# A change to a kernel

A Trainium2 kernel in raw Bass. Each change is traced through the code before it is run; then its result is given, and at the end why.

## The inputs

From the reference program:

~~~python
kernel_name = 'mk_decoder_postln_d2_seqx_r4_b2a90a'
~~~

The reference program's inputs, by name, type and shape:

~~~text
x: float32 [4, 512, 256]
ctx_1024: float32 [4, 64, 256]
mask_Bx1xSxS2_bf0: bool [4, 1, 512, 64]
L0_attn_W_qkv: float32 [256, 768]
L0_attn_b_qkv: float32 [768]
L0_attn_W_out: float32 [256, 256]
L0_attn_b_out: float32 [256]
L0_xattn_Wq: float32 [256, 256]
L0_xattn_bq: float32 [256]
L0_xattn_Wk: float32 [256, 256]
L0_xattn_bk: float32 [256]
L0_xattn_Wv: float32 [256, 256]
L0_xattn_bv: float32 [256]
L0_xattn_Wo: float32 [256, 256]
L0_xattn_bo: float32 [256]
L0_ffn_routing_W: float32 [8, 256]
L0_ffn_expert_bias: float32 [8]
L0_ffn_sW1: float32 [256, 128]
L0_ffn_sb1: float32 [128]
L0_ffn_sW2: float32 [128, 256]
L0_ffn_sb2: float32 [256]
L0_ffn_rW1: float32 [8, 256, 128]
L0_ffn_rb1: float32 [8, 128]
L0_ffn_rW2: float32 [8, 128, 256]
L0_ffn_rb2: float32 [8, 256]
L1_attn_W: float32 [768, 256]
L1_attn_b: float32 [768]
L1_xattn_q_w: float32 [256, 256]
L1_xattn_q_b: float32 [256]
L1_xattn_k_w: float32 [256, 256]
L1_xattn_k_b: float32 [256]
L1_xattn_v_w: float32 [256, 256]
L1_xattn_v_b: float32 [256]
L1_xattn_o_w: float32 [256, 256]
L1_xattn_o_b: float32 [256]
L1_ffn_w_router: float32 [256, 8]
L1_ffn_w1: float32 [8, 256, 512]
L1_ffn_w3: float32 [8, 256, 512]
L1_ffn_w2: float32 [8, 512, 256]
L1_ffn_sw1: float32 [256, 512]
L1_ffn_sw3: float32 [256, 512]
L1_ffn_sw2: float32 [512, 256]
~~~

## The kernel

This version passes the check below. Parts that the changes do not touch are left out, as marked.

~~~python
from contextlib import ExitStack
import concourse.bass as bass
from concourse import mybir
F32 = mybir.dt.float32
BF16 = mybir.dt.bfloat16
U8 = mybir.dt.uint8
U32 = mybir.dt.uint32
ALU = mybir.AluOpType
ACT = mybir.ActivationFunctionType
AX = mybir.AxisListType
P = 128
B, S, D = 4, 512, 256
NT, KC = S // P, D // P
H, DH = 16, 16
SK = 64
NE = 8
# ... lines 17 to 19 left out
NJ = 4
HT = S // H
TR = HT // NJ
TERMS_Q = (0, 0, 1, 1, 0, 2)
TERMS_K = (0, 1, 0, 1, 2, 0)
NTERM = len(TERMS_Q)
ROWS6 = NTERM * DH
# ... lines 27 to 37 left out
COL_COLS = {"a_qk": 4, "x0_q": 2, "x0_k": 2, "d_q": 2, "d_k": 2, "x1_q": 2, "x1_qs": 2,
# ... lines 39 to 44 stand in the diff
        out[name] = (at, at + n)
# ... lines 46 to 50 left out
KO, K_ALL = offsets(CONST_COLS)
# ... lines 52 to 71 stand in the diff
        W = sb("W", [P, W_ALL])
# ... lines 73 to 76 left out
        identb = sb("identb", [P, P], BF16)
        causalb = sb("causalb", [P, P], BF16)
        X = sb("X", [P, NT, D])
        XT = sb("XT", [P, KC, S])
        XF = sb("XF", [P, NT, D])
        XTF = sb("XTF", [P, KC, S])
        wbuf = sb("wbuf", [P, NBUF, 768])
        hsF = sb("hsF", [P, 2, HALF])
        hmF = sb("hmF", [P, 2, HALF])
        cmbF = sb("cmbF", [P, NT, NE])
        stats = sb("stats", [P, 2, NT, 6])
        mv = sb("mv", [P, 2, NT, 2])
        veps = sb("veps", [P, 2, NT])
# ... lines 90 to 95 stand in the diff
        sc = r_q6[:, 3, :].rearrange("p (u h k) -> p u h k", u=2, k=SK)
        r_qpos = sb("r_qpos", [P, 4, 1024])
        qpos = r_qpos[:].rearrange("p a b -> p (a b)").bitcast(BF16).rearrange("p (g c r) -> p g c r", c=H, r=TR)
# ... lines 99 to 112 stand in the diff
        rinv = sb("rinv", [P, H * NJ])
# ... lines 114 to 119 left out
        pen = sb("pen", [P, NT, SK])
# ... lines 121 to 125 left out
        ga = sb("ga", [P, 8, NT, NE])
# ... lines 127 to 129 left out
        M = bank[0:4]
        FH, FY = bank[4:6], bank[6:8]
# ... lines 132 to 135 left out
        def w(name):
            a, b = WO[name]
            return W[:, a:b].rearrange("p (k n) -> p k n", k=KC)
# ... lines 139 to 147 left out
        ident = const("ident")
# ... lines 149 to 172 left out
        def step(front, back):
            with nc.Block() as block:
# ... lines 175 to 183 left out
                def _(sp):
# ... lines 185 to 202 left out
                    if back is not None:
# ... lines 204 to 209 stand in the diff
                                .then_inc(s[f"a_ps{part}"], 16)
                        for part in range(3):
                            sp.wait_ge(s[f"a_ps{part}"], 16)
                            for dst, base, terms in ((q6, 0, TERMS_Q), (k6, 2, TERMS_K)):
                                src = p_scr[part, base:base + 2].rearrange("b (c e) s -> e (b c) s", e=DH)
                                for n, term in enumerate(terms):
                                    if term == part:
# ... lines 217 to 235 stand in the diff
                @block.tensor
                def _(pe):
# ... lines 238 to 242 left out
                    def token_major(dst, src, t, wt):
                        for k in range(KC):
                            last = mm(dst, src[:, k, t * P:(t + 1) * P], wt[:, k, :],
                                      start=(k == 0), stop=(k == KC - 1))
                        return last
# ... lines 248 to 278 left out
                    def turn_x(st, src):
                        for t in range(NT):
# ... lines 281 to 284 left out
                            for k in range(KC):
                                last = tr(M[2 + k][:, t * P:(t + 1) * P], src[:, t, k * P:(k + 1) * P], ident)
# ... lines 287 to 292 stand in the diff
                                last = tr(M[2 + k][:, t * P:(t + 1) * P], otok[:, t, k * P:(k + 1) * P], ident)
# ... lines 294 to 303 stand in the diff
                    for blk in range(4):
                        feature_major(M[blk][:, :], w("a_qk"), blk * P, XT).then_inc(s["a_qk"], 1)
# ... lines 306 to 327 left out
                    for n in range(2):
                        for k in range(KC):
# ... lines 330 to 382 stand in the diff
                                t, g = divmod(u, 2)
                                if u >= 2:
                                    pe.wait_ge(s["x_sm"], u0 + u - 1)
                                mm(M[u % 2][:, :], qT[:, g, t * P:(t + 1) * P], kb[n][:, g, :, :],
                                   start=True, stop=True).then_inc(s["x_s"], 1)
                            if 1 <= u <= 2 * tiles:
                                v_ = u - 1
                                pe.wait_ge(s["x_ex"], u0 + v_ + 1)
                                if u0 + v_:
                                    pe.wait_ge(s["x_pt"], u0 + v_)
                                for pr in range(4):
                                    last = tr(M[2][:, pr * P:(pr + 1) * P], pb[:, v_ % 2, pr * P:(pr + 1) * P], ident)
                                last.then_inc(s["x_tp"], 1)
                            if u >= 2:
                                v_ = u - 2
                                t, g = divmod(v_, 2)
                                pe.wait_ge(s["x_pt"], u0 + v_ + 1)
                                if g == 0 and t >= 1:
                                    pe.wait_ge(s["x_on"], t0 + t)
                                for pr in range(4):
                                    at = (4 * g + pr) * 2 * DH
                                    last = mm(M[3][:, at:at + 2 * DH], ptb[:, v_ % 2, pr * P:(pr + 1) * P],
# ... lines 405 to 419 stand in the diff
                                last = mm(M[0][:, t * NE:(t + 1) * NE], xt[:, k, t * P:(t + 1) * P],
# ... lines 421 to 424 left out
                    for e in range(NE + 2):
# ... lines 426 to 431 left out
                        if e >= 1:
                            n = e - 1
                            pe.wait_ge(s["e_s"], n + 1)
                            for t in range(NT):
                                if n >= 1 and t % 2 == 0:
                                    pe.wait_ge(s["e_ev"], 2 * (n - 1) + t // 2 + 1)
                                last = mm(M[2 + t // 2][:, (t % 2) * D:(t % 2 + 1) * D], hs[:, n % 2, t * P:(t + 1) * P],
# ... lines 439 to 446 stand in the diff
                    last.then_inc(s["e_tp"], 1)
                    pe.wait_ge(s["e_ct"], 1)
                    for t in range(NT):
                        if t % 2 == 0:
                            pe.wait_ge(s["e_ev"], 2 * NE + t // 2 + 1)
                        last = mm(M[2 + t // 2][:, (t % 2) * D:(t % 2 + 1) * D], cmbT[:, t * P:(t + 1) * P], b2[:],
# ... lines 453 to 459 stand in the diff
                    for blk in range(KC):
                        feature_major(M[2 + blk][:, :], w("d_k"), blk * P, XT).then_inc(s["d_qk"], 1)
# ... lines 462 to 468 left out
                    for j in range(NT):
                        if j >= 2:
                            pe.wait_ge(s["d_ev"], j + 1)
                        for k in range(KC):
# ... lines 473 to 479 stand in the diff
                        pe.wait_ge(s["d_vn"], j + 1)
                        for t in range(NT):
                            last = mm(M[2 + t // 2][:, (t % 2) * D:(t % 2 + 1) * D], ex[:, j, t * P:(t + 1) * P],
                                      vtok[:, j, :], start=(j == 0 and t % 2 == 0), stop=(j == NT - 1),
# ... lines 484 to 490 stand in the diff
                            for k in range(KC):
# ... lines 492 to 494 left out
                    last.then_inc(s["x_q"], 1)
# ... lines 496 to 502 stand in the diff
                def _(act):
                    A = nc.scalar.activation
                    def slot(k):
                        if 1 <= k <= FS:
                            j = k - 1
# ... lines 508 to 514 stand in the diff
                        return
                    def xt_copy(st, dst):
                        act.wait_ge(s["xt_ps"], st + 1)
                        A(dst[:, 0, :], M[2][:, :], ACT.Copy).then_inc(s["xt_a"], 1)
# ... lines 519 to 524 stand in the diff
                        A(qkf[:, blk, :], M[blk][:, :], ACT.Identity, bias=col("a_qk")[:, blk:blk + 1],
                          scale=SCALE_A if blk < 2 else 1.0).then_inc(s["a_qkf"], 1)
                    for blk in range(4):
                        act.wait_ge(s["a_qkf"], blk + 1)
                        A(parts[:, 0, blk, :], qkf[:, blk, :], ACT.Copy).then_inc(s["a_hi"], 1)
# ... lines 530 to 557 stand in the diff
                                act.wait_ge(s["x_sub"], u0 + u + 1)
                                if u >= 2:
                                    act.wait_ge(s["x_tp"], u0 + u - 1)
                                    act.wait_ge(s["x_rs"], u0 + u - 1)
                                A(pb[:, u % 2, :], sc[:, u % 2, :, :].rearrange("p a b -> p (a b)"), ACT.Exp)\
                                    .then_inc(s["x_ex"], 1)
                            if u >= 1:
                                v_ = u - 1
                                act.wait_ge(s["x_tp"], u0 + v_ + 1)
                                if v_ >= 2:
# ... lines 568 to 582 stand in the diff
                            act.wait_ge(s["g_a"], 1)
# ... lines 584 to 587 left out
                        if e >= 2:
# ... lines 589 to 597 stand in the diff
                        A(qT[:, blk, :], M[blk][:, :], ACT.Identity, bias=col("d_q")[:, blk:blk + 1],
                          scale=1.0 / D).then_inc(s["x_qt"], 1)
                    for j in range(NT):
# ... lines 601 to 612 stand in the diff
                @block.gpsimd
                def _(pool):
# ... lines 615 to 628 left out
                    def add_bias(st, name):
                        pool.wait_ge(s["xt_ps"], st + 1)
                        pool.tensor_tensor(X[:], X[:], row(name).unsqueeze(1).to_broadcast([P, NT, D]), ALU.add)\
# ... lines 632 to 655 stand in the diff
                @block.vector
                def _(v):
                    V = nc.vector
                    def evacuate(e, half):
                        v.wait_ge(s["f_y"], 2 * (HB1 * e + HB1 - 1) + half + 1)
# ... lines 661 to 669 stand in the diff
                                                              cmbF[:, t, e - 1:e], XF[:, t, :], ALU.mult, ALU.add)
# ... lines 671 to 683 left out
                    def slot(k):
# ... lines 685 to 690 stand in the diff
                                .then_inc(s["f_m"], 1)
# ... lines 692 to 707 left out
                    def ot_copy(n, tiles):
                        v.wait_ge(s["o_tp"], n + 1)
                        V.tensor_copy(OT[:, 1, 0:tiles * P], M[3][:, 0:tiles * P]).then_inc(s["o_tv"], 1)
                    def add_result(banks, r0, sums):
                        for g, b in enumerate(banks):
                            v.wait_ge(s["r_done"], r0 + g + 1)
                            n = 2 if len(banks) == 2 else 1
                            V.tensor_tensor(X[:, 2 * g:2 * g + n, :],
                                            M[b][:, 0:n * D].rearrange("p (t d) -> p t d", t=n),
                                            X[:, 2 * g:2 * g + n, :], ALU.add).then_inc(s["ln_sum"], 1)
# ... lines 718 to 727 stand in the diff
# ... lines 728 to 765 left out
                    for n in range(2):
                        for half in range(2):
                            rows_ = slice(SK * half, SK * half + SK)
                            src = M[2][rows_, n * D:(n + 1) * D].rearrange("p (a b e) -> p a b e", b=2, e=DH)
# ... lines 770 to 809 stand in the diff
                    def cross(n, tiles, u0, t0, penalty, extra):
                        for u in range(2 * tiles + 2):
# ... lines 812 to 832 left out
                            if u >= 2 and u % 2 == 1:
# ... lines 834 to 838 left out
                                V.tensor_tensor(otok[:, t, :].rearrange("p (h e) -> p h e", e=DH),
                                                M[3][:, 0:D].rearrange("p (h e) -> p h e", e=DH),
# ... lines 841 to 851 stand in the diff
# ... lines 852 to 887 left out
                    for e in range(1, NE + 2):
                        if e == 1:
# ... lines 890 to 892 left out
                            V.tensor_scalar(ga[:, 2], ga[:, 1], 1.0, None, ALU.add).then_inc(s["g_b"], 1)
                            v.wait_ge(s["g_b"], 1)
                            V.tensor_scalar(ga[:, 3], ga[:, 2], -1.0, None, ALU.add).then_inc(s["g_b"], 1)
                            v.wait_ge(s["g_b"], 2)
                            V.tensor_scalar(ga[:, 5], ga[:, 3], 0.0, None, ALU.is_equal).then_inc(s["g_b"], 1)
                            V.tensor_scalar(ga[:, 6], ga[:, 3], 1e-30, None, ALU.max).then_inc(s["g_b"], 1)
                            v.wait_ge(s["g_b"], 4)
                            V.reciprocal(ga[:, 3], ga[:, 6]).then_inc(s["g_b"], 1)
                            V.tensor_tensor(ga[:, 7], ga[:, 5], ga[:, 1], ALU.mult).then_inc(s["g_b"], 1)
                            v.wait_ge(s["g_b"], 6)
                            V.tensor_tensor(ga[:, 5], ga[:, 3], ga[:, 1], ALU.mult).then_inc(s["g_b"], 1)
                            v.wait_ge(s["g_b"], 7)
                            v.wait_ge(s["g_l"], 1)
                            V.tensor_tensor(ga[:, 3], ga[:, 5], ga[:, 4], ALU.mult).then_inc(s["g_b"], 1)
                            v.wait_ge(s["g_b"], 8)
                            V.tensor_tensor(ga[:, 6], ga[:, 3], ga[:, 7], ALU.add).then_inc(s["g_b"], 1)
# ... lines 909 to 914 left out
                            V.tensor_tensor(cmb[:], ga[:, 6], ga[:, 3], ALU.mult).then_inc(s["g_cmb"], 1)
# ... lines 916 to 923 stand in the diff
# ... lines 924 to 940 left out
                    for j in range(NT):
                        v.wait_ge(s["d_ex"], j + 1)
                        V.reciprocal(rinv[:, j:j + 1], rsum[:, j:j + 1]).then_inc(s["d_rz"], 1)
# ... lines 944 to 950 stand in the diff
# ... lines 951 to 960 left out
                    for blk in range(KC):
                        V.tensor_tensor(qT[:, blk, 0:P], hs[:, 0, blk * P:(blk + 1) * P], hs[:, 1, blk * P:(blk + 1) * P],
# ... lines 963 to 969 stand in the diff
                        v.wait_ge(s["f_out"], 16)
# ... lines 971 to 980 left out
                    V.tensor_scalar(ga[:, 2, :, 0:1], ga[:, 1, :, 0:1], 1.0, None, ALU.add).then_inc(s["g_b"], 1)
# ... lines 982 to 988 left out
                    v.wait_ge(s["g_b"], 13)
# ... lines 990 to 996 stand in the diff
# ... lines 997 to 1002 left out
def kernel(**inputs):
# ... lines 1004 to 1028 left out
    weights = np.concatenate([packed[n] for n in W_COLS], 1)
# ... lines 1030 to 1033 left out
    rows = np.concatenate([row_of[n] for n in ROW_COLS])
# ... lines 1035 to 1039 left out
    cols = np.concatenate([col_of[n].reshape(-1, P).T for n in COL_COLS], 1)
    experts = np.stack([np.concatenate([chunks(a[:, u:u + P]), chunks(b[:, u:u + P]), c[u:u + P]], 1)
                        for a, b, c in
                        [(g["L1_ffn_sw1"], g["L1_ffn_sw3"], g["L1_ffn_sw2"])] +
                        [(g["L1_ffn_w1"][i], g["L1_ffn_w3"][i], g["L1_ffn_w2"][i]) for i in range(NE)]
                        for u in range(0, HID1, P)])
    p = np.arange(P)
    pos = (p % TR) * H + p // TR
    half = DH // 2
# ... lines 1049 to 1059 left out
    consts = np.concatenate([np.asarray(const_of[n], np.float32) for n in CONST_COLS], 1)
# ... lines 1061 to 1064 left out
    feed, args = {}, []
    for name, a in arrays.items():
        a = np.ascontiguousarray(a)
        feed[f"in_{name}"] = a
# ... lines 1069 to 1076 stand in the diff
~~~

## The check

Each version is built for the chip and then run in the instruction-level simulator with its race detector on. The run must end, and the outputs must be finite and agree with the reference within bounds. A version can fail by a data race, a semaphore race, a deadlock, NaN or inf, wrong values, a read of memory that it has not written, or a refusal by the build. The simulator fills memory that was never written with NaN and refuses most reads of bytes that still belong to an earlier tile.

## Change 1, to the kernel above

~~~diff
--- before.py
+++ after.py
@@ -39,6 +39,8 @@
             "x1_k": 2, "x1_ks": 2, "f0_b1": 9}
 CONST_COLS = {"ident": 128, "causal": 128, "window": 64, "blk": 8,
               "ropeq": 256, "ropek": 128, "iota": 8, "expo": 8}
+def share(i, n, total):
+    return (i + 1) * total // n - i * total // n
 def offsets(cols):
     at, out = 0, {}
     for name, n in cols.items():
@@ -52,20 +54,25 @@
 SEMS = """x_in ctx_in pen_in xt_ps xt_a xt_v x_bias
 ln_sum ln_st ln_ag ln_ep ln_rs ln_done r_done
 a_qk a_qkf a_hi a_r1 a_mid a_lo a_ps0 a_ps1 a_ps2 a_q6 a_v a_vt a_vd a_vre
-a_qr a_s a_mx a_ex a_tp a_ptv a_pta a_pv a_ri a_on a_od a_ot
+a_qr a_kr a_one a_s a_mx a_nt a_nh a_nr a_nm a_nl a_ns a_nd a_st a_ex a_pv a_ri a_on a_od a_ot
 o_tp o_ta o_tv
 c_tp c_ct c_k c_v c_kb0 c_ka c_kc c_kb1 c_vb pen
 x_q x_qt x_qa x_s x_sm x_mx x_sub x_ex x_rs x_tp x_pt x_pv x_ri x_on
 g_lg g_ls g_mx g_ix g_if g_oh g_sum g_a g_e g_b g_l g_c g_p g_cmb
 e_h e_s e_y e_ev e_tp e_ct
 d_qk d_ev d_v d_s d_mx d_ex d_rz d_vn
-f_w0 f_w1 f_w2 f_w3 f_h f_s f_m f_y f_ev f_st f_ag f_ep f_rs f_ln f_out""".split()
+f_w0 f_w1 f_w2 f_w3 f_h f_s f_u f_m f_y f_ev f_st f_ag f_ep f_rs f_ln f_out""".split()
 CH = HB1 * (NE + 1)
 FS = 2 * CH
 SLOTS = FS + 5
 HALF = S // 2
+TILES = H * NJ
+NEG = 3
+ROWS9 = ROWS6 + NEG
+F_START, F_PREP, F_MAX, F_NEG, F_HEADS, F_OUT = 4, 12, 8, 3, 6, 3
+F_CROSS, F_MOE, F_KEYS, F_LN = 12, 4, 4, (2, 1)
 NBUF = 4
-def decoder(nc, x, ctx_in, mask, weights, rows, cols, consts, b2rows, experts, out, v_scr, o_scr, p_scr):
+def decoder(nc, x, ctx_in, mask, weights, rows, cols, consts, b2rows, experts, out, v_scr, o_scr, p_scr, n_scr):
     with ExitStack() as ctx:
         def sb(name, shape, dt=F32):
             return ctx.enter_context(nc.sbuf_tensor(name, shape, dt))
@@ -90,6 +97,7 @@
         rstd = sb("rstd", [P, 2, NT])
         r_q6 = sb("r_q6", [P, 4, 1024])
         q6 = r_q6[:].rearrange("p a b -> p (a b)").bitcast(BF16).rearrange("p (c s) -> p c s", c=H)
+        kpos = r_q6[:].rearrange("p a b -> p (a b)").bitcast(BF16).rearrange("p (g c r) -> p g c r", c=H, r=TR)
         otok = r_q6[:, 0, :].rearrange("p (t d) -> p t d", t=NT)
         OT = r_q6[:, 1, :].rearrange("p (k s) -> p k s", k=KC)
         qT = r_q6[:, 2, :].rearrange("p (k s) -> p k s", k=KC)
@@ -99,14 +107,19 @@
         kT = r_qpos[:, 0, :].rearrange("p (k s) -> p k s", k=KC)
         hs = r_qpos[:, 1, :].rearrange("p (u s) -> p u s", u=2)
         ex = r_qpos[:, 2:4, :].rearrange("p a (b s) -> p (a b) s", b=2)
-        k6 = sb("k6", [P, H, S], BF16)
+        r_k6 = sb("r_k6", [P, 4096])
+        k6 = r_k6[:].bitcast(BF16).rearrange("p (c s) -> p c s", c=H)
+        vpos = r_k6[:, 0:TILES * 3 * DH].rearrange("p (g e) -> p g e", e=3 * DH)
         r_parts = sb("r_parts", [P, 3072])
         parts = r_parts[:].bitcast(BF16).rearrange("p (q b s) -> p q b s", q=3, b=4)
         pb = r_parts[:, 0:1024].rearrange("p (u s) -> p u s", u=2)
+        pt = r_parts[:, 0:2048].rearrange("p (u s) -> p u s", u=4)
+        rec = r_parts[0:DH, 2048:3072].rearrange("p (u s) -> p u s", u=2)
+        negp = r_parts[0:TILES, 2048:2048 + NEG * P // 2].bitcast(BF16).rearrange("p (q n) -> p q n", q=NEG)
+        negr = r_parts[0:TILES, 2304:2304 + P]
         ptb = r_parts[:, 1024:2048].rearrange("p (u s) -> p u s", u=2)
         qkf = sb("qkf", [P, 4, S])
-        vpos = qkf[:, 0:2, :].rearrange("p a (g e) -> p (a g) e", e=DH)
-        opos = qkf[:, 2:4, :].rearrange("p a (g e) -> p (a g) e", e=DH)
+        opos = qkf[0:DH].rearrange("p a s -> p (a s)").rearrange("p (b c s) -> p b c s", b=2, c=H)
         vtok = sb("vtok", [P, NT, D])
         nmax = sb("nmax", [P, H * NJ])
         rsum = sb("rsum", [P, H * NJ])
@@ -204,6 +217,7 @@
                         load_chunk(0)
                         load_chunk(1)
                     if front is not None:
+                        fill(F_START)
                         for part, ready in ((0, "a_hi"), (1, "a_mid"), (2, "a_lo")):
                             sp.wait_ge(s[ready], 4)
                             sp.dma_start(p_scr[part].rearrange("b p s -> p b s"), parts[:, part])\
@@ -217,19 +231,30 @@
                                         sp.dma_start(dst[DH * n:DH * n + DH], src).then_inc(s["a_q6"], 16)
                         sp.wait_ge(s["a_vt"], 2)
                         sp.dma_start(v_scr.rearrange("(t p) f -> p t f", p=P), vtok[:]).then_inc(s["a_vd"], 16)
+                        fill(F_PREP)
                         sp.wait_ge(s["a_vd"], 16)
-                        sp.wait_ge(s["a_lo"], 4)
+                        sp.wait_ge(s["a_kr"], 4)
                         v_src = v_scr.rearrange("(g r) (c e) -> r c g e", r=TR, e=DH)
                         for r in range(TR):
-                            sp.dma_start(vpos[r:P:TR], v_src[r]).then_inc(s["a_vre"], 16)
-                        fill(6)
-                        fill(33)
-                        sp.wait_ge(s["a_on"], 2)
-                        o_dst = o_scr.rearrange("(g r) (c e) -> r c g e", r=TR, e=DH)
-                        for r in range(TR):
-                            sp.dma_start(o_dst[r], opos[r:P:TR]).then_inc(s["a_od"], 16)
-                        sp.wait_ge(s["a_od"], 16 * TR)
-                        sp.dma_start(otok, o_scr.rearrange("(t p) f -> p t f", p=P)).then_inc(s["a_ot"], 16)
+                            sp.dma_start(vpos[r:P:TR, :, 0:DH], v_src[r]).then_inc(s["a_vre"], 16)
+                        for i in range(TILES):
+                            fill(share(i, TILES, F_MAX))
+                        sp.wait_ge(s["a_ns"], 1)
+                        sp.dma_start(n_scr.rearrange("q g n -> g q n"), negp[:]).then_inc(s["a_nd"], 16)
+                        sp.wait_ge(s["a_nd"], 16)
+                        sp.dma_start(qpos[ROWS6:ROWS9].rearrange("q g c r -> q g (c r)"), n_scr)\
+                            .then_inc(s["a_nd"], 16)
+                        fill(F_NEG)
+                        o_dst = o_scr.rearrange("(c e) t -> e c t", e=DH)
+                        for m in range(TILES + 2):
+                            if m % 8 == 1 and m > 1:
+                                g = m // 8 - 1
+                                sp.wait_ge(s["a_on"], 2 * g + 2)
+                                sp.dma_start(o_dst[:, :, 2 * HT * g:2 * HT * (g + 1)], opos[:, g % 2])\
+                                    .then_inc(s["a_od"], 16)
+                            fill(share(m, TILES + 2, F_HEADS))
+                        sp.wait_ge(s["a_od"], 16 * H // 2)
+                        sp.dma_start(XT[:], o_scr.rearrange("(k p) t -> p k t", p=P)).then_inc(s["a_ot"], 16)
                     fill(SLOTS)
                     if back is not None:
                         sp.wait_ge(s["f_out"], 16)
@@ -287,6 +312,11 @@
                         last.then_inc(s["xt_ps"], 1)
                         pe.wait_ge(s["xt_a"], st + 1)
                         pe.wait_ge(s["xt_v"], st + 1)
+                    def output(wt, src, tiles):
+                        for t in range(tiles):
+                            last = token_major(M[t // 2][:, (t % 2) * D:(t % 2 + 1) * D], src, t, wt)
+                            if t % 2 == 1 or t == tiles - 1:
+                                last.then_inc(s["r_done"], 1)
                     def project(n_o, wt, tiles):
                         for t in range(tiles):
                             for k in range(KC):
@@ -294,10 +324,8 @@
                         last.then_inc(s["o_tp"], 1)
                         pe.wait_ge(s["o_ta"], n_o + 1)
                         pe.wait_ge(s["o_tv"], n_o + 1)
-                        for t in range(tiles):
-                            last = token_major(M[t // 2][:, (t % 2) * D:(t % 2 + 1) * D], OT, t, wt)
-                            if t % 2 == 1 or t == tiles - 1:
-                                last.then_inc(s["r_done"], 1)
+                        output(wt, OT, tiles)
+                    fill(F_START)
                     pe.wait_ge(w_in[0], 64)
                     pe.wait_ge(w_in[1], 16)
                     turn_x(0, X)
@@ -330,53 +358,58 @@
                             last = mm(M[2][:, n * D:(n + 1) * D], cT[:, k, :, :], w(f"x{n}_v")[:, k, :],
                                       start=(k == 0), stop=(k == KC - 1))
                     last.then_inc(s["c_v"], 1)
-                    fill(6)
-                    n_tiles = H * NJ
-                    for i in range(n_tiles + 2):
-                        if i < n_tiles:
-                            h, j = divmod(i, NJ)
-                            if i < 2:
-                                pe.wait_ge(s["a_vt"], i + 1)
-                            else:
-                                pe.wait_ge(s["a_ex"], i - 1)
-                            if i % H == 0:
-                                pe.wait_ge(s["a_qr"], i // H + 1)
-                            tok = HT * h
-                            ks = k6[0:ROWS6, :, tok:tok + TR * (j + 1)].rearrange("p c (j r) -> p j c r", r=TR)
-                            mm(M[i % 2][:, 0:P * (j + 1)], qpos[0:ROWS6, i, :, :], ks, start=True, stop=True)
-                            mm(M[i % 2][:, P * j:P * (j + 1)], identb[:], causalb[:], start=False, stop=True,
-                               skip_group_check=True).then_inc(s["a_s"], 1)
-                        if 1 <= i <= n_tiles:
-                            n = i - 1
-                            j = n % NJ
-                            pe.wait_ge(s["a_ex"], n + 1)
-                            if n == 0:
-                                pe.wait_ge(s["c_vb"], 4)
-                            else:
-                                pe.wait_ge(s["a_ptv"] if n % 2 else s["a_pta"], (n + 1) // 2)
-                            for jj in range(j + 1):
-                                last = tr(M[2][:, jj * P:(jj + 1) * P], pb[:, n % 2, jj * P:(jj + 1) * P], ident)
-                            last.then_inc(s["a_tp"], 1)
-                        if i >= 2:
-                            n = i - 2
-                            h, j = divmod(n, NJ)
+                    fill(F_PREP)
+                    for i in range(TILES):
+                        h, j = divmod(i, NJ)
+                        if i < 2:
+                            pe.wait_ge(s["a_vt"], i + 1)
+                        elif i == 2:
+                            pe.wait_ge(s["c_vb"], 4)
+                        elif i == 3:
+                            pe.wait_ge(s["c_kb1"], 2)
+                        else:
+                            pe.wait_ge(s["a_mx"], i - 3)
+                        if i % H == 0:
+                            pe.wait_ge(s["a_qr"], i // H + 1)
+                            pe.wait_ge(s["a_kr"], i // H + 1)
+                        mm(M[i % 4][:, 0:P * (j + 1)], qpos[0:ROWS6, i, :, :],
+                           kpos[0:ROWS6, NJ * h:i + 1, :, :].rearrange("p g c r -> p g (c r)"), start=True, stop=True)
+                        mm(M[i % 4][:, P * j:P * (j + 1)], identb[:], causalb[:], start=False, stop=True,
+                           skip_group_check=True).then_inc(s["a_s"], 1)
+                        fill(share(i, TILES, F_MAX))
+                    pe.wait_ge(s["a_mx"], TILES)
+                    tr(M[2][0:TILES, 0:P], nmax[:, 0:TILES], ident).then_inc(s["a_nt"], 1)
+                    fill(F_NEG)
+                    pe.wait_ge(s["a_nd"], 32)
+                    pe.wait_ge(s["a_one"], 1)
+                    for m in range(TILES + 2):
+                        if m < TILES:
+                            h, jj = divmod(m, NJ)
+                            if m >= 2:
+                                pe.wait_ge(s["a_ex"], m - 1)
+                            mm(M[m % 2][:, 0:P * (NJ - jj)], kpos[0:ROWS9, m, :, :],
+                               qpos[0:ROWS9, m:NJ * (h + 1), :, :].rearrange("p g c r -> p g (c r)"),
+                               start=True, stop=True)
+                            mm(M[m % 2][:, 0:P], causalb[:], identb[:], start=False, stop=True,
+                               skip_group_check=True).then_inc(s["a_st"], 1)
+                        if m >= 2:
+                            n = m - 2
+                            h, jj = divmod(n, NJ)
                             if n == 0:
                                 pe.wait_ge(s["a_vre"], 16 * TR)
-                                pe.wait_ge(s["c_kb1"], 2)
-                            if n == 32:
-                                pe.wait_ge(s["a_on"], 1)
-                            pe.wait_ge(s["a_ptv"] if n % 2 == 0 else s["a_pta"], n // 2 + 1)
-                            for jj in range(j + 1):
-                                last = mm(M[3][:, (n % 32) * DH:(n % 32 + 1) * DH],
-                                          ptb[:, n % 2, jj * P:(jj + 1) * P], vpos[:, NJ * h + jj, :],
-                                          start=(jj == 0), stop=(jj == j))
-                            last.then_inc(s["a_pv"], 1)
-                        if i % 2:
-                            fill(1)
-                    fill(3)
+                                pe.wait_ge(s["a_one"], 2)
+                                pe.wait_ge(s["a_nr"], 1)
+                            if jj == 0 and h >= 2:
+                                pe.wait_ge(s["a_on"], h - 1)
+                            pe.wait_ge(s["a_ex"], n + 1)
+                            mm(M[2 + h % 2][0:3 * DH, P * jj:S], vpos[:, n, :], pt[:, n % 4, 0:P * (NJ - jj)],
+                               start=(jj == 0), stop=(jj == NJ - 1), skip_group_check=True).then_inc(s["a_pv"], 1)
+                        fill(share(m, TILES + 2, F_HEADS))
+                    fill(F_OUT)
                     pe.wait_ge(s["a_ot"], 16)
-                    project(0, w("a_o"), NT)
-                    fill(3)
+                    pe.wait_ge(s["a_ex"], TILES)
+                    output(w("a_o"), XT, NT)
+                    fill(sum(F_LN))
                     def cross(n, tiles, u0, t0, extra):
                         for u in range(2 * tiles + 2):
                             if u < 2 * tiles:
@@ -405,15 +438,15 @@
                                               vb[n][:, 4 * g + pr, :, :], start=True, stop=True)
                                 last.then_inc(s["x_pv"], 1)
                             if u < 2 * tiles:
-                                fill(extra + 1 - u % 2)
+                                fill(share(u, 2 * tiles, extra))
                         pe.wait_ge(s["x_on"], t0 + tiles)
                     turn_x(1, X)
                     for blk in range(KC):
                         feature_major(M[blk][:, :], w("x0_q"), blk * P, XT).then_inc(s["x_q"], 1)
                     pe.wait_ge(s["x_qt"], 2)
-                    cross(0, NT, 0, 0, 1)
-                    project(1, w("x0_o"), NT)
-                    fill(3)
+                    cross(0, NT, 0, 0, F_CROSS)
+                    project(0, w("x0_o"), NT)
+                    fill(sum(F_LN))
                     def route(name, xt):
                         for t in range(NT):
                             for k in range(KC):
@@ -439,8 +472,8 @@
                                           f0_w2[:, n, :], start=True, stop=True)
                                 if t % 2:
                                     last.then_inc(s["e_y"], 1)
-                        if e % 2 and e <= NE:
-                            fill(1)
+                        if 1 <= e <= NE:
+                            fill(share(e - 1, NE, F_MOE))
                     pe.wait_ge(s["g_cmb"], 1)
                     for t in range(NT):
                         last = tr(M[1][0:NE, t * P:(t + 1) * P], cmb[:, t, :], ident)
@@ -453,7 +486,7 @@
                                   start=True, stop=True)
                         if t % 2:
                             last.then_inc(s["e_y"], 1)
-                    fill(3)
+                    fill(sum(F_LN))
                     turn_x(3, X)
                     for blk in range(KC):
                         feature_major(M[blk][:, :], w("d_q"), blk * P, XT).then_inc(s["d_qk"], 1)
@@ -473,7 +506,7 @@
                             last = mm(M[(2 + j) % 4][:, :], kT[:, k, j * P:(j + 1) * P], qT[:, k, :],
                                       start=(k == 0), stop=(k == KC - 1))
                         last.then_inc(s["d_s"], 1)
-                    fill(4)
+                    fill(F_KEYS)
                     pe.wait_ge(s["d_ex"], 2)
                     for j in range(NT):
                         pe.wait_ge(s["d_ex"], j + 1)
@@ -484,7 +517,7 @@
                                       skip_group_check=True)
                             if j == NT - 1 and t % 2:
                                 last.then_inc(s["r_done"], 1)
-                    fill(3)
+                    fill(sum(F_LN))
                     turn_x(4, X)
                     for n, name in enumerate(("x1_q", "x1_qs")):
                         for blk in range(KC):
@@ -496,7 +529,7 @@
                     fill(SLOTS)
                     pe.wait_ge(s["x_qt"], 6)
                     cross(1, 1, 2 * NT, NT, 0)
-                    project(2, w("x1_o"), 1)
+                    project(1, w("x1_o"), 1)
                     turn_x(5, XF)
                     route("f1_r", XTF)
                 @block.scalar
@@ -508,7 +541,7 @@
                             act.wait_ge(s["f_h"], j + 1)
                             if j >= 2:
                                 act.wait_ge(s["f_m"], j - 1)
-                            A(hsF[:, j % 2, :], FH[j % 2][:, 0:HALF], ACT.Silu).then_inc(s["f_s"], 1)
+                            A(hsF[:, j % 2, :], FH[j % 2][:, 0:HALF], ACT.Tanh, scale=0.5).then_inc(s["f_s"], 1)
                     fill = slots(slot)
                     if front is None:
                         fill(SLOTS)
@@ -519,6 +552,7 @@
                     def ot_copy(n, tiles):
                         act.wait_ge(s["o_tp"], n + 1)
                         A(OT[:, 0, 0:tiles * P], M[2][:, 0:tiles * P], ACT.Copy).then_inc(s["o_ta"], 1)
+                    fill(F_START)
                     xt_copy(0, XT)
                     for blk in range(4):
                         act.wait_ge(s["a_qk"], blk + 1)
@@ -530,28 +564,26 @@
                     for blk in range(4):
                         act.wait_ge(s["a_r1"], blk + 1)
                         A(parts[:, 1, blk, :], qkf[:, blk, :], ACT.Copy).then_inc(s["a_mid"], 1)
-                    fill(6)
-                    n_tiles = H * NJ
-                    for i in range(n_tiles + 2):
-                        if i < n_tiles:
-                            j = i % NJ
-                            act.wait_ge(s["a_mx"], i + 1)
-                            if i >= 2:
-                                act.wait_ge(s["a_tp"], i - 1)
-                            A(pb[:, i % 2, 0:P * (j + 1)], M[i % 2][:, 0:P * (j + 1)], ACT.Exp,
-                              bias=nmax[:, i:i + 1], accum_out=rsum[:, i:i + 1]).then_inc(s["a_ex"], 1)
-                        if 1 <= i <= n_tiles and (i - 1) % 2 == 1:
-                            n = i - 1
-                            j = n % NJ
-                            act.wait_ge(s["a_tp"], n + 1)
-                            if n >= 2:
-                                act.wait_ge(s["a_pv"], n - 1)
-                            A(ptb[:, 1, 0:P * (j + 1)], M[2][:, 0:P * (j + 1)], ACT.Copy).then_inc(s["a_pta"], 1)
-                        if i % 2:
-                            fill(1)
-                    fill(3)
-                    ot_copy(0, NT)
-                    fill(3)
+                    fill(F_PREP)
+                    act.wait_ge(s["a_qr"], 4)
+                    act.wait_ge(s["a_q6"], 16 * 2 * NTERM)
+                    for g in range(4):
+                        A(kpos[0:ROWS6, H * g:H * g + H],
+                          k6[0:ROWS6, :, P * g:P * g + P].rearrange("p c (g r) -> p g c r", r=TR), ACT.Copy)\
+                            .then_inc(s["a_kr"], 1)
+                    for i in range(TILES):
+                        fill(share(i, TILES, F_MAX))
+                    fill(F_NEG)
+                    for m in range(TILES + 2):
+                        if m < TILES:
+                            act.wait_ge(s["a_st"], m + 1)
+                            if m >= 4:
+                                act.wait_ge(s["a_pv"], m - 3)
+                            n_q = P * (NJ - m % NJ)
+                            A(pt[:, m % 4, 0:n_q], M[m % 2][:, 0:n_q], ACT.Exp).then_inc(s["a_ex"], 1)
+                        fill(share(m, TILES + 2, F_HEADS))
+                    fill(F_OUT)
+                    fill(sum(F_LN))
                     def cross(tiles, u0, extra):
                         for u in range(2 * tiles + 1):
                             if u < 2 * tiles:
@@ -568,15 +600,15 @@
                                     act.wait_ge(s["x_pv"], u0 + v_ - 1)
                                 A(ptb[:, v_ % 2, :], M[2][:, :], ACT.Copy).then_inc(s["x_pt"], 1)
                             if u < 2 * tiles:
-                                fill(extra + 1 - u % 2)
+                                fill(share(u, 2 * tiles, extra))
                     xt_copy(1, XT)
                     for blk in range(KC):
                         act.wait_ge(s["x_q"], blk + 1)
                         A(qT[:, blk, :], M[blk][:, :], ACT.Identity, bias=col("x0_q")[:, blk:blk + 1],
                           scale=SCALE_X).then_inc(s["x_qt"], 1)
-                    cross(NT, 0, 1)
-                    ot_copy(1, NT)
-                    fill(3)
+                    cross(NT, 0, F_CROSS)
+                    ot_copy(0, NT)
+                    fill(sum(F_LN))
                     xt_copy(2, XT)
                     for e in range(NE + 1):
                         if e == 1:
@@ -589,9 +621,9 @@
                             act.wait_ge(s["e_y"], 2 * (e - 1))
                         A(hs[:, e % 2, :], M[e % 2][:, :], ACT.Silu, bias=col("f0_b1")[:, e:e + 1])\
                             .then_inc(s["e_s"], 1)
-                        if e % 2:
-                            fill(1)
-                    fill(3)
+                        if e >= 1:
+                            fill(share(e - 1, NE, F_MOE))
+                    fill(sum(F_LN))
                     xt_copy(3, XT)
                     for blk in range(KC):
                         act.wait_ge(s["d_qk"], blk + 1)
@@ -601,12 +633,12 @@
                         act.wait_ge(s["d_mx"], j + 1)
                         A(ex[:, j, :], M[(2 + j) % 4][:, :], ACT.Exp, bias=nmax[:, j:j + 1],
                           accum_out=rsum[:, j:j + 1]).then_inc(s["d_ex"], 1)
-                    fill(4)
-                    fill(3)
+                    fill(F_KEYS)
+                    fill(sum(F_LN))
                     xt_copy(4, XT)
                     fill(SLOTS)
                     cross(1, 2 * NT, 0)
-                    ot_copy(2, 1)
+                    ot_copy(1, 1)
                     xt_copy(5, XTF)
                     act.wait_ge(s["g_a"], 2)
                     A(ga[:, 1, :, 0:1], ga[:, 0, :, 0:1], ACT.Exp).then_inc(s["g_e"], 1)
@@ -632,24 +664,30 @@
                             .then_inc(s["x_bias"], 1)
                     def main_rsqrt(st):
                         rsqrt(0, "ln_ag", NT * (st + 1), "ln_ep", "ln_rs", st + 1)
+                    pool.memset(kpos[ROWS6:ROWS9], 1.0).then_inc(s["a_one"], 1)
+                    pool.wait_ge(s["a_one"], 1)
                     add_bias(0, "a_o")
-                    fill(6 + 33 + 3)
+                    pool.wait_ge(s["x_bias"], 1)
+                    pool.wait_ge(s["a_kr"], 4)
+                    pool.memset(vpos[:, :, DH:3 * DH], 1.0).then_inc(s["a_one"], 1)
+                    pool.wait_ge(s["a_one"], 2)
+                    fill(F_START + F_PREP + F_MAX + F_NEG + F_HEADS + F_OUT)
                     main_rsqrt(0)
-                    fill(3)
+                    fill(sum(F_LN))
                     add_bias(1, "x0_o")
-                    fill(3 * NT)
+                    fill(F_CROSS)
                     main_rsqrt(1)
-                    fill(3)
+                    fill(sum(F_LN))
                     add_bias(2, "f0_o")
                     pool.wait_ge(s["g_c"], 1)
                     pool.tensor_tensor(ga[:, 6], ga[:, 5], expo[:, 4:5].unsqueeze(1).to_broadcast([P, NT, NE]),
                                        ALU.pow).then_inc(s["g_p"], 1)
-                    fill(4)
+                    fill(F_MOE)
                     main_rsqrt(2)
-                    fill(3)
-                    fill(4)
+                    fill(sum(F_LN))
+                    fill(F_KEYS)
                     main_rsqrt(3)
-                    fill(3)
+                    fill(sum(F_LN))
                     add_bias(4, "x1_o")
                     fill(SLOTS)
                     main_rsqrt(4)
@@ -661,9 +699,9 @@
                         if e >= 1:
                             v.wait_ge(s["f_ev"], 2 * (e - 1) + half + 1)
                         if e == 0:
-                            last = V.tensor_tensor(XF[:, 2 * half:2 * half + 2, :],
-                                                   FY[half][:, :].rearrange("p (t d) -> p t d", t=2),
-                                                   XF[:, 2 * half:2 * half + 2, :], ALU.add)
+                            last = V.scalar_tensor_tensor(XF[:, 2 * half:2 * half + 2, :],
+                                                          FY[half][:, :].rearrange("p (t d) -> p t d", t=2), 0.5,
+                                                          XF[:, 2 * half:2 * half + 2, :], ALU.mult, ALU.add)
                         else:
                             for t in (2 * half, 2 * half + 1):
                                 last = V.scalar_tensor_tensor(XF[:, t, :], FY[half][:, (t % 2) * D:(t % 2 + 1) * D],
@@ -685,6 +723,9 @@
                         if 1 <= k <= FS:
                             j = k - 1
                             v.wait_ge(s["f_s"], j + 1)
+                            V.scalar_tensor_tensor(hsF[:, j % 2, :], hsF[:, j % 2, :], 1.0, FH[j % 2][:, 0:HALF],
+                                                   ALU.add, ALU.mult).then_inc(s["f_u"], 1)
+                            v.wait_ge(s["f_u"], j + 1)
                             if j >= 2:
                                 v.wait_ge(s["f_y"], j - 1)
                             V.tensor_tensor(hmF[:, j % 2, :], FH[j % 2][:, HALF:S], hsF[:, j % 2, :], ALU.mult)\
@@ -718,10 +759,11 @@
                     def layernorm(st, ready, count, dst):
                         statistics(0, X, ready, count, "ln_st", "ln_ag", NT * st)
                         if st < 4:
-                            fill(2)
+                            fill(F_LN[0])
                         normalise(0, X, dst, "ln_rs", st + 1, "ln_done")
                         if st < 4:
-                            fill(1)
+                            fill(F_LN[1])
+                    fill(F_START)
                     v.wait_ge(s["pen_in"], 16)
                     V.tensor_scalar(pen[:], mask8[:], GONE, 10.0, ALU.mult, ALU.mult).then_inc(s["pen"], 1)
                     xt_copy(0, XT)
@@ -770,40 +812,46 @@
                             bias = row(f"x{n}_v")[rows_].rearrange("p (a b e) -> p a b e", b=2, e=DH)
                             V.tensor_tensor(vb[n][rows_, :, half, :], src[:, :, half, :], bias[:, :, half, :], ALU.add)\
                                 .then_inc(s["c_vb"], 1)
-                    fill(6)
+                    fill(F_PREP)
                     v.wait_ge(s["a_q6"], 16 * 2 * NTERM)
                     for g in range(4):
                         V.tensor_copy(qpos[0:ROWS6, H * g:H * g + H],
                                       q6[0:ROWS6, :, P * g:P * g + P].rearrange("p c (g r) -> p g c r", r=TR))\
                             .then_inc(s["a_qr"], 1)
-                    def heads_out(g):
-                        v.wait_ge(s["a_ex"], 32 * (g + 1))
-                        V.reciprocal(rinv[:, 32 * g:32 * g + 32], rsum[:, 32 * g:32 * g + 32]).then_inc(s["a_ri"], 1)
-                        v.wait_ge(s["a_ri"], g + 1)
-                        v.wait_ge(s["a_pv"], 32 * (g + 1))
-                        V.tensor_tensor(opos[:, 32 * g:32 * g + 32, :], M[3][:, :].rearrange("p (n e) -> p n e", e=DH),
-                                        rinv[:, 32 * g:32 * g + 32].unsqueeze(2).to_broadcast([P, 32, DH]), ALU.mult)\
-                            .then_inc(s["a_on"], 1)
-                    n_tiles = H * NJ
-                    for i in range(n_tiles + 2):
-                        if i < n_tiles:
-                            j = i % NJ
-                            v.wait_ge(s["a_s"], i + 1)
-                            V.tensor_reduce(nmax[:, i:i + 1], M[i % 2][:, 0:P * (j + 1)], AX.X, ALU.max,
-                                            negate=True).then_inc(s["a_mx"], 1)
-                        if 1 <= i <= n_tiles and (i - 1) % 2 == 0:
-                            n = i - 1
-                            j = n % NJ
-                            v.wait_ge(s["a_tp"], n + 1)
-                            if n >= 2:
-                                v.wait_ge(s["a_pv"], n - 1)
-                            V.tensor_copy(ptb[:, 0, 0:P * (j + 1)], M[2][:, 0:P * (j + 1)]).then_inc(s["a_ptv"], 1)
-                        if i in (33, 65):
-                            heads_out(i // 64)
-                        if i % 2:
-                            fill(1)
-                    fill(3)
-                    ot_copy(0, NT)
+                    for i in range(TILES):
+                        v.wait_ge(s["a_s"], i + 1)
+                        V.tensor_reduce(nmax[:, i:i + 1], M[i % 4][:, 0:P * (i % NJ + 1)], AX.X, ALU.max,
+                                        negate=True).then_inc(s["a_mx"], 1)
+                        fill(share(i, TILES, F_MAX))
+                    v.wait_ge(s["a_nt"], 1)
+                    neg = M[2][0:TILES, 0:P]
+                    V.tensor_copy(negp[:, 0, :], neg).then_inc(s["a_nh"], 1)
+                    v.wait_ge(s["a_nh"], 1)
+                    V.tensor_tensor(negr[:], neg, negp[:, 0, :], ALU.subtract).then_inc(s["a_nr"], 1)
+                    v.wait_ge(s["a_nr"], 1)
+                    V.tensor_copy(negp[:, 1, :], negr[:]).then_inc(s["a_nm"], 1)
+                    v.wait_ge(s["a_nm"], 1)
+                    V.tensor_tensor(negp[:, 2, :], negr[:], negp[:, 1, :], ALU.subtract).then_inc(s["a_ns"], 1)
+                    fill(F_NEG)
+                    for m in range(TILES + 2):
+                        if m % 4 == 1 and m > 1:
+                            h = m // 4 - 1
+                            bank_h = M[2 + h % 2]
+                            v.wait_ge(s["a_pv"], NJ * (h + 1))
+                            if h >= 2:
+                                v.wait_ge(s["a_on"], h - 1)
+                            V.reciprocal(rec[:, h % 2, :], bank_h[2 * DH:3 * DH, :]).then_inc(s["a_ri"], 1)
+                            v.wait_ge(s["a_ri"], h + 1)
+                            g, odd = divmod(h, 2)
+                            if g >= 2 and not odd:
+                                v.wait_ge(s["a_od"], 16 * (g - 1))
+                            V.tensor_tensor(
+                                opos[:, g % 2, :, HT * odd:HT * odd + HT].rearrange("p c (j r) -> p j c r", r=TR),
+                                bank_h[0:DH, :].rearrange("p (j c r) -> p j c r", j=NJ, c=H),
+                                rec[:, h % 2, :].rearrange("p (j c r) -> p j c r", j=NJ, c=H), ALU.mult)\
+                                .then_inc(s["a_on"], 1)
+                        fill(share(m, TILES + 2, F_HEADS))
+                    fill(F_OUT)
                     v.wait_ge(s["x_bias"], 1)
                     add_result((0, 1), 0, 0)
                     layernorm(0, "ln_sum", 2, X)
@@ -841,11 +889,11 @@
                                                 rinv[:, H * t:H * t + H].unsqueeze(2).to_broadcast([P, H, DH]), ALU.mult)\
                                     .then_inc(s["x_on"], 1)
                             if u < 2 * tiles:
-                                fill(extra + 1 - u % 2)
+                                fill(share(u, 2 * tiles, extra))
                     xt_copy(1, XT)
                     v.wait_ge(s["pen"], 1)
-                    cross(0, NT, 0, 0, lambda t: pen[:, t, :], 1)
-                    ot_copy(1, NT)
+                    cross(0, NT, 0, 0, lambda t: pen[:, t, :], F_CROSS)
+                    ot_copy(0, NT)
                     v.wait_ge(s["x_bias"], 2)
                     add_result((0, 1), 2, 2)
                     layernorm(1, "ln_sum", 4, X)
@@ -916,8 +964,8 @@
                             v.wait_ge(s["g_cmb"], 1)
                         else:
                             leave(e - 1)
-                        if e % 2 and e <= NE:
-                            fill(1)
+                        if 1 <= e <= NE:
+                            fill(share(e - 1, NE, F_MOE))
                     v.wait_ge(s["e_tp"], 1)
                     V.tensor_copy(cmbT[:], M[1][0:NE, :]).then_inc(s["e_ct"], 1)
                     leave(NE + 1)
@@ -944,7 +992,7 @@
                         v.wait_ge(s["d_rz"], j + 1)
                         V.tensor_scalar(vtok[:, j, :], vtok[:, j, :], rinv[:, j:j + 1], None, ALU.mult)\
                             .then_inc(s["d_vn"], 1)
-                    fill(4)
+                    fill(F_KEYS)
                     v.wait_ge(s["xt_ps"], 4)
                     add_result((2, 3), 4, 4)
                     layernorm(3, "ln_sum", 6, X)
@@ -963,7 +1011,7 @@
                                         ALU.add).then_inc(s["x_qt"], 1)
                     fill(SLOTS)
                     cross(1, 1, 2 * NT, NT, lambda t: const("window"), 0)
-                    ot_copy(2, 1)
+                    ot_copy(1, 1)
                     v.wait_ge(s["x_bias"], 4)
                     add_result((0,), 6, 6)
                     if back is not None:
@@ -990,7 +1038,9 @@
                     V.tensor_tensor(ga[:, 6], oh[:, 1], ga[:, 4, :, 0:1].to_broadcast([P, NT, NE]), ALU.mult)\
                         .then_inc(s["g_b"], 1)
                     v.wait_ge(s["g_b"], 14)
-                    V.tensor_tensor(cmbF[:], ga[:, 5], ga[:, 6], ALU.add).then_inc(s["g_cmb"], 1)
+                    V.tensor_tensor(ga[:, 0], ga[:, 5], ga[:, 6], ALU.add).then_inc(s["g_b"], 1)
+                    v.wait_ge(s["g_b"], 15)
+                    V.tensor_scalar(cmbF[:], ga[:, 0], 0.5, None, ALU.mult).then_inc(s["g_cmb"], 1)
             nc.all_engine_barrier()
             engines = (nc.gpsimd, nc.sync, nc.scalar, nc.vector, nc.tensor)
             for n, each in enumerate(s.values()):
@@ -1069,8 +1119,9 @@
         args.append(nc.dram_tensor(f"in_{name}", a.shape, mybir.dt.from_np(a.dtype), kind="ExternalInput").ap())
     args.append(nc.dram_tensor("result", (B, S, D), F32, kind="ExternalOutput").ap())
     args.append(nc.dram_tensor("v_scr", (S, D), F32, kind="Internal").ap())
-    args.append(nc.dram_tensor("o_scr", (S, D), F32, kind="Internal").ap())
+    args.append(nc.dram_tensor("o_scr", (D, S), F32, kind="Internal").ap())
     args.append(nc.dram_tensor("p_scr", (3, 4, P, S), BF16, kind="Internal").ap())
+    args.append(nc.dram_tensor("n_scr", (NEG, TILES, P), BF16, kind="Internal").ap())
     decoder(nc, *args)
     r = run_bass_kernel_spmd(nc, [feed], core_ids=[0])
     return r.results[0]["result"]
~~~

### Trace

1. Hunks in order.
- `share` splits a slot total over a loop.
- `SEMS` drops `a_tp`, `a_ptv`, `a_pta` and adds `a_kr a_one a_nt a_nh a_nr a_nm a_nl a_ns a_nd a_st f_u`. Constants: TILES=64, NEG=3, ROWS9=99, plus the slot shares.
- Buffers: `kpos` over `r_q6`; `vpos` in `r_k6`; `pt`, `rec`, `negp`, `negr` in `r_parts`; `opos` in `qkf[0:16]`.
- SP: v gather, `n_scr` round trip, eight `o_scr` stores on `a_od`, then a load into XT.
- PE: max pass on M[0..3], transpose into M[2], transposed scores on M[0..1], PV on M[2..3], `output` from XT.
- ACT: `kpos` copies, Exp into `pt`, Tanh in the FFN slot.
- Pool: two memsets. DVE: maxima, three-way split, head division, `f_u`, halved `cmbF`.
- Host: transposed `o_scr`, new `n_scr`. The `project`/`ot_copy` indices drop by one.

2. Is `kpos` safe over `q6`? DVE waits `a_q6` 192, copies q6 to qpos in four steps (`a_qr` 4). ACT waits `a_qr` 4 and `a_q6` 192, then writes rows 0:96. The DMAs into q6 touch rows 16n..16n+15 for n<6, so rows 96:99 belong to the pool memset of 1.0, and PE waits `a_one` 1. Start partition 96 is a quadrant start. Closed.

3. Is `vpos` safe over `k6`? It takes 64·48=3072 of 4096 words. ACT's reads of k6 end at `a_kr` 4. SP waits `a_kr` 4 before the gathers and Pool waits it before the second memset, whose columns 16:48 are disjoint from the gathered 0:16. PE waits `a_vre` 128 and `a_one` 2 before the first PV. `v_src[r]` is [16,64,16] and `vpos[r:P:TR, :, 0:DH]` is [16,64,16]. These match.

4. Max pass, banks i%4. Trips 0 and 1 wait `a_vt`; trip 2 waits `c_vb` 4 for M[2]; trip 3 waits `c_kb1` 2. Trip 4 waits `a_mx` 1, trip 63 waits `a_mx` 60, which is tile 59 in the same bank. At i=16, `a_qr` 2 and `a_kr` 2 cover tiles 16..31. Keys 4h..i stay within that group. The transpose into M[2][0:64,0:128] follows `a_mx` 64.

5. Split of the negated maxima. DVE reads M[2] twice, ending at `a_nr` 1. PV for head 0 overwrites M[2] after `a_nr` 1, so the bank is ordered. `negp` occupies words 2048..2239 and `negr` 2304..2431, apart. Parts' DMA readers ended before `a_q6` 192. SP waits `a_ns`, stores, waits `a_nd` 16, and loads `qpos[96:99]`; PE waits 32. One transfer at a time is in flight on `a_nd`, so both waits have a single meaning.

6. Arithmetic of transposed scores: `causalb` stationary with `identb` moving gives the transposed mask, on the first 128 columns, the diagonal block. Ones in kpos rows 96:99 times three negative parts add −max per query. PV accumulates columns 128·jj..512 with start at jj=0 covering the whole bank. Rows 32:48 are sums, rows 0:16 the outputs. Reading the sums at partition 32 is quadrant aligned. The values agree.

7. Head loop rings. Scores m=2 wait `a_ex` 1; m=63 waits 62. `pt` slot m%4: m=4 waits `a_pv` 1. PV for h=2 (m=10) waits `a_on` 1, and DVE divides head 0 at m=5. At m=65 DVE waits `a_pv` 64, met by n=63 at PE's m=65. `rec` reaches over old `negp`, but `a_pv` 4 follows PE's `a_nd` 32. No cycle appears.

8. `opos` double buffer and `a_od`. SP runs `sp.wait_ge(s["a_on"], 2 * g + 2)` then `sp.dma_start(o_dst[:, :, 2 * HT * g:2 * HT * (g + 1)], opos[:, g % 2])` with `.then_inc(s["a_od"], 16)`, at m=9,17,…,65, g=0..7. DVE, before reusing a half, runs `v.wait_ge(s["a_od"], 16 * (g - 1))`. For g=2 (h=4, m=21) the value is 16, meant to show DMA 0 finished.
Question: can another increment meet it? DMA 1 is issued once `a_on` reaches 4, that is after head 3 at m=17, before DVE's head 4 at m=21. Between DMA 0 and DMA 1 SP waits only on `a_on` and the fill slots' own semaphores; nothing printed waits on `a_od`. So both transfers may be in flight while DVE waits for 16.
The Trainium skill's page on DMA says each engine posts its own increment and that, with two DMAs in flight sharing one semaphore, a wait for the first's total can pass before it has landed. Here DMA 1's increments can fill DMA 0's count, and DVE may overwrite `opos[:, 0]` while DMA 0 still reads it.

9. Could something else order them? For g=3 the wait is 32, with DMA 2 possibly in flight beside DMAs 0 and 1; the same form repeats to g=7 (96, DMA 6 possible). Only the final `16 * H // 2` = 128 counts everything. Sharing the SP queue gives no completion order according to the same page. The unchanged code keeps `a_ps0`, `a_ps1`, `a_ps2` apart for three overlapping stores, and one `f_w` per buffer, which are separate names for in-flight transfers. The question stays open as a fault.

10. Remaining places. XT load follows `a_od` 128, and PE's projection reads of XT ended long before; o_scr row c·16+e maps to (k p), token 32h+8j+r matches. `output` writes M[0], M[1] after `a_ex` 64. `r_done` still gains 2. Pool's `add_bias(0)` writes X, waited through `x_bias`.

11. FFN: tanh(x/2)+1 times x is 2·silu(x); the shared path multiplies by 0.5 and `cmbF` is halved, so the result agrees. `f_u` orders the in-place write of hsF before its read. `ga[:, 0]` is last read by earlier waited operations as printed; some lines are left out.

12. Slots: each engine uses 4, 12, 8, 3, 6, 3 at the same points, and work waited on lies before the corresponding fill. The slot bodies on PE and SP are left out; the printed lines show no cycle.

13. Weighing: addresses, banks, values and slot order hold. One fault remains, `a_od` shared by overlapping stores and waited at partial totals by DVE. The ambiguous wait at g=2 comes before any actual overwrite could be seen as a data race. The forecast is a semaphore race; the doubt is whether the detector treats the queue's stores as ordered.

Verdict before the run: it fails with a semaphore race (chance of passing: 16 in 100).

### Result

The version failed with a semaphore race.

~~~text
SemaphoreRace: DVE (I-1750) waits for semaphore $145 a_od >= 16, which can be met by SP (I-128) (incremented it to 16) and also by SP (I-130) (incremented it to 32): on hardware the wait may pass after either.
~~~

## Trying a fix

Step 8 found this fault: DVE's `a_od` >= 16 is the g=2 wait, and SP (I-128), then SP (I-130), are stores 0 and 1, likely in flight together. Step 9's later partial waits share it. Each `opos` half needs its own semaphore; the final wait must cover both.

~~~diff
--- before.py
+++ after.py
@@ -55,5 +55,5 @@
 ln_sum ln_st ln_ag ln_ep ln_rs ln_done r_done
 a_qk a_qkf a_hi a_r1 a_mid a_lo a_ps0 a_ps1 a_ps2 a_q6 a_v a_vt a_vd a_vre
-a_qr a_kr a_one a_s a_mx a_nt a_nh a_nr a_nm a_nl a_ns a_nd a_st a_ex a_pv a_ri a_on a_od a_ot
+a_qr a_kr a_one a_s a_mx a_nt a_nh a_nr a_nm a_nl a_ns a_nd a_st a_ex a_pv a_ri a_on a_od0 a_od1 a_ot
 o_tp o_ta o_tv
 c_tp c_ct c_k c_v c_kb0 c_ka c_kc c_kb1 c_vb pen
@@ -252,7 +252,8 @@
                                 sp.wait_ge(s["a_on"], 2 * g + 2)
                                 sp.dma_start(o_dst[:, :, 2 * HT * g:2 * HT * (g + 1)], opos[:, g % 2])\
-                                    .then_inc(s["a_od"], 16)
+                                    .then_inc(s[f"a_od{g % 2}"], 16)
                             fill(share(m, TILES + 2, F_HEADS))
-                        sp.wait_ge(s["a_od"], 16 * H // 2)
+                        for half in range(2):
+                            sp.wait_ge(s[f"a_od{half}"], 16 * H // 4)
                         sp.dma_start(XT[:], o_scr.rearrange("(k p) t -> p k t", p=P)).then_inc(s["a_ot"], 16)
                     fill(SLOTS)
@@ -845,5 +846,5 @@
                             g, odd = divmod(h, 2)
                             if g >= 2 and not odd:
-                                v.wait_ge(s["a_od"], 16 * (g - 1))
+                                v.wait_ge(s[f"a_od{g % 2}"], 16 * (g // 2))
                             V.tensor_tensor(
                                 opos[:, g % 2, :, HT * odd:HT * odd + HT].rearrange("p c (j r) -> p j c r", r=TR),
~~~

Before group g, DVE waits for 16 * (g // 2) on its half's semaphore, exactly the stores up to g-2. Store g follows `a_on` 2g+2, which DVE raises after that wait, so its increment is ordered after it. Four stores per half make 64 each at the final waits. One semaphore more is allocated. The remaining risk is a wrong value or a second race hidden behind the first message; the printed order shows neither. Chance of passing: 82 in 100.

The patched version passed the check.

The run confirms that one semaphore per `opos` half clears the message and that no further fault shows in the check; the patched version was not run on a chip. It cures the fault. Stores of different halves may still overlap, so the double buffer is kept, and the price is one more semaphore name. The same edit mends DVE's later partial waits. The final wait at 128 counted every store and was sound; it is rewritten only because the count is now split over two names.

## Why change 1 failed

The rule that decides is the one in the Trainium skill's DMA page: a DMA's engines post their increments independently, so two DMAs in flight on one semaphore can jointly fill the first one's count. An increment that a wait does not count is safe when it is ordered after that wait, or after the increments counted. Store 1's was ordered after neither.

Before the change `a_od` was waited only at `16 * TR`, the total of all its stores. A chip could be harmed: DVE may overwrite `opos[:, 0]` while store 0 still reads it.

The trace in hindsight. The forecast was right, and steps 8 and 9 decided it. Recounted, step 12 is false in one detail: only PE, ACT and DVE take 4, 12, 8, 3, 6, 3 at those points. SP has no `fill(F_OUT)` and goes on to `fill(SLOTS)`, and Pool takes all 36 in one `fill` after its memsets. The verdict does not rest on it. The result settles the doubt in step 13: for this wait the checker does not treat the increments of the SP queue's stores on `a_od` as ordered. Steps 8, 11 and 12 lean on left-out lines: the slot bodies on SP and PE, and earlier uses of `ga`. The patched version passed, so the check found no second fault behind the first.

To carry over. When a change turns one final DMA wait into a ring with partial waits, check for each partial wait that every increment it does not count is ordered after the wait, or after the increments it counts. Where that does not hold, give the transfers that may be in flight together separate semaphores, as here one per buffer half, or add the missing order.
